# A change to a kernel

A Trainium2 kernel in Tile for eight cores. Each change is traced through the code before it is run; then its result is given, and at the end why.

## The inputs

From the reference program:

~~~python
kernel_name = 'mk_decoder_postln_d1_seqx_r8_d47cce'
~~~

The reference program's inputs, by name, type and shape, before any split over the cores:

~~~text
x: bfloat16 [16, 128, 256]
ctx_512: bfloat16 [16, 128, 64]
L0_xattn_Wq: bfloat16 [256, 256]
L0_xattn_Wkv_expand: bfloat16 [512, 64]
L0_xattn_Wout: bfloat16 [256, 256]
L0_ffn_gate_w: bfloat16 [256, 32]
L0_ffn_w_gate: bfloat16 [32, 256, 96]
L0_ffn_w_up: bfloat16 [32, 256, 96]
L0_ffn_w_down: bfloat16 [32, 96, 256]
~~~

## The kernel

This version passes the check below.

~~~python
import ml_dtypes
import numpy as np
import concourse.bass as bass
from concourse import mybir
from concourse.masks import make_identity
BF = mybir.dt.bfloat16
F32 = mybir.dt.float32
ALU = mybir.AluOpType
ACTF = mybir.ActivationFunctionType
AX = mybir.AxisListType
PSUM = bass.MemoryType.PSUM
EPS = 1e-5
def input_shard_spec():
    return {
        "x": (("core_a", "core_b", "hbm"), None, None),
        "ctx_512": (("core_a", "core_b", "hbm"), None, None),
    }
def _token_of_partition():
    p = np.arange(128)
    return (p // 64) * 64 + 2 * (p % 32) + (p // 32) % 2
def _pack(parts):
    off, cols, n = {}, [], 0
    for k, v in parts.items():
        off[k] = (n, v.shape[1])
        n += v.shape[1]
        cols.append(v)
    return np.concatenate(cols, 1).astype(ml_dtypes.bfloat16), off
def _constants():
    tok = _token_of_partition()
    p = np.arange(128)
    vone = np.repeat(p[:, None] // 32 == np.arange(4)[None, :], 2, 1).astype(float)
    wrong = np.zeros((128, 2, 4, 2))
    for half in range(2):
        wrong[:, :, :, half] = (1e30 * (tok % 2 != half))[:, None, None]
    tri = np.zeros((128, 129))
    tri[:, :128] = tok[:, None] < tok[None, :]
    tri[:, 128] = 1.0
    sel = np.zeros((128, 4, 128))
    for g in range(4):
        sel[p % 32 == g, g] = 1.0
    eb = np.zeros((128, 8, 4, 32))
    for e in range(32):
        eb[e, e // 4, e % 4] = 1.0
    first = {
        "vone": vone,
        "wrong": wrong.reshape(128, -1),
        "causal": np.where(p[None, :] > tok[:, None], -1e30, 0.0),
    }
    second = {
        "sel": sel.reshape(128, -1),
        "tri": tri,
        "eb": eb.reshape(128, -1),
    }
    hm = (p[:, None] // 16 % 2 == np.arange(2)[None, :]).astype(np.float32)
    return [_pack(q) for q in (first, second)], hm
def kernel(tc, ins, outs):
    nc = tc.nc
    out = outs[0]
    x, ctx = ins["x"], ins["ctx_512"]
    wq, wkv, wo = ins["L0_xattn_Wq"], ins["L0_xattn_Wkv_expand"], ins["L0_xattn_Wout"]
    gw, wgate, wup, wdown = (ins["L0_ffn_" + k] for k in ("gate_w", "w_gate", "w_up", "w_down"))
    ENG = mybir.EngineType
    packs, hm_np = _constants()
    cdram = [nc.inline_tensor(p, name=f"cpack{i}") for i, (p, _) in enumerate(packs)]
    hdram = nc.inline_tensor(hm_np, name="hpack")
    pref = np.zeros((8, 2, 16), np.float32)
    for r in range(8):
        for b in range(2):
            pref[r, b, : 2 * r + b] = 1.0
    pdram = nc.inline_tensor(pref.reshape(8, 32), name="ppack")
    with (
        tc.sbuf_pool(name="const", bufs=1) as cp,
        tc.psum_pool(name="ps", bufs=1) as pp,
    ):
        uid = [0]
        def bank(k, shape, dtype=F32):
            uid[0] += 1
            return pp.tile(shape, dtype, name=f"ps{uid[0]}", offset=2048 * k)
        def sb(shape, dtype, name):
            return cp.tile(shape, dtype, name=name)
        xn = [sb([128, 256], BF, f"xn{b}") for b in range(2)]
        xp = [sb([128, 256], BF, f"xp{b}") for b in range(2)]
        xv = [sb([128, 4, 256], BF, f"xv{b}") for b in range(2)]
        cpk = [sb(list(p.shape), BF, f"cpk{i}") for i, (p, _) in enumerate(packs)]
        ctxs = sb([128, 2, 64], BF, "ctxs")
        wkvn = sb([128, 4, 64], BF, "wkvn")
        wqn = sb([128, 2, 256], BF, "wqn")
        won = sb([128, 2, 256], BF, "won")
        gws = sb([128, 2, 32], BF, "gws")
        hm = sb([128, 2], F32, "hm")
        ident_t = sb([128, 128], BF, "ident")
        ident = ident_t[:]
        nc.sync.dma_start(out=xn[0][:], in_=x[0])
        nc.scalar.preload_act_table_set("natural_log_exp_and_others")
        make_identity(nc, ident)
        nc.gpsimd.dma_start(out=hm[:], in_=hdram[:, :])
        nc.sync.dma_start(out=xn[1][:], in_=x[1])
        nc.scalar.dma_start(out=ctxs[:], in_=ctx[:, :, :].rearrange("b s c -> s b c"))
        nc.scalar.dma_start(out=wkvn[:], in_=wkv[:, :].rearrange("(a p) c -> p a c", p=128))
        def load_xv(b):
            v = x[b].rearrange("(s j par) c -> j s (par c)", s=2, par=2)
            for m in range(4):
                nc.sync.dma_start(
                    out=xv[b][m * 32 : m * 32 + 32, :, :].rearrange("j (s p) c -> j s (p c)", s=2), in_=v
                )
        def load_xp(b, eng):
            for s in range(2):
                v = x[b, s * 64 : s * 64 + 64, :].rearrange("(i par) c -> par i c", par=2)
                eng.dma_start(out=xp[b][s * 64 : s * 64 + 64, :], in_=v)
        nc.sync.dma_start(out=cpk[0][:], in_=cdram[0][:, :])
        load_xv(0)
        load_xp(0, nc.gpsimd)
        nc.sync.dma_start(out=wqn[:], in_=wq[:, :].rearrange("(a p) c -> p a c", p=128))
        load_xv(1)
        load_xp(1, nc.gpsimd)
        nc.sync.dma_start(out=cpk[1][:], in_=cdram[1][:, :])
        nc.sync.dma_start(out=won[:], in_=wo[:, :].rearrange("(a p) c -> p a c", p=128))
        nc.sync.dma_start(out=gws[:], in_=gw[:, :].rearrange("(p c) e -> p c e", c=2))
        pid = nc.gpsimd.partition_id()
        prf = sb([32, 2, 16], F32, "prf")
        nc.gpsimd.dma_start(
            out=prf[:].rearrange("e b t -> e (b t)"),
            in_=pdram[bass.ds(pid, 1), :].to_broadcast([32, 32]),
        )
        wgs = sb([128, 2, 3072], BF, "wgs")
        wus = sb([128, 2, 3072], BF, "wus")
        wds = sb([128, 8, 3, 256], BF, "wds")
        for q in range(2):
            e0 = q * 16
            for ws, wd in ((wgs, wgate), (wus, wup)):
                for c in range(2):
                    nc.sync.dma_start(
                        out=ws[:, c, e0 * 96 : e0 * 96 + 1536].rearrange("p (e i) -> p e i", i=96),
                        in_=wd[e0 : e0 + 16].rearrange("e (p c) i -> c p e i", c=2)[c],
                    )
        nc.sync.dma_start(
            out=wds[:].rearrange("p t k h -> p t (k h)"),
            in_=wdown[:, :, :].rearrange("e i h -> (e i h)").rearrange("(t p f) -> p t f", t=8, p=128),
        )
        def C(i, name, p=128):
            o, w = packs[i][1][name]
            return cpk[i][:p, o : o + w]
        causal = C(0, "causal")
        identb = ident.unsqueeze(1).to_broadcast([128, 4, 128])
        causalb = causal.unsqueeze(1).to_broadcast([128, 4, 128])
        sel = C(1, "sel").rearrange("p (h k) -> p h k", h=4)
        eb = C(1, "eb", 32).rearrange("e (t f) -> e t f", t=8)
        mhalf = sb([128, 1], F32, "mhalf")
        nc.gpsimd.memset(mhalf[:], -0.5)
        epst = sb([128, 1], F32, "epst")
        nc.gpsimd.memset(epst[:], EPS)
        def layernorm(z, o, tag, on_act):
            st = sb([128, 6], F32, "st" + tag)
            nc.vector.bn_stats(st[:], z)
            ag = sb([128, 2], F32, "ag" + tag)
            nc.vector.bn_aggr(ag[:], st[:])
            rs = sb([128, 1], F32, "rs" + tag)
            if on_act:
                ln = sb([128, 1], F32, "ln" + tag)
                nc.scalar.activation(ln[:], ag[:, 1:2], ACTF.Ln, bias=epst[:])
                last_exp.append(nc.scalar.activation(rs[:], ln[:], ACTF.Exp, scale=-0.5))
            else:
                ve = sb([128, 1], F32, "ve" + tag)
                nc.vector.tensor_scalar(ve[:], ag[:, 1:2], EPS, None, ALU.add)
                nc.gpsimd.tensor_tensor(rs[:], ve[:], mhalf[:], ALU.pow)
            nc.vector.tensor_scalar(o, z, ag[:, 0:1], rs[:], ALU.subtract, ALU.mult)
        x1n = [None, None]
        last_exp = []
        def tokens(g):
            return slice(g // 2 * 64 + g % 2, g // 2 * 64 + g % 2 + 63, 2)
        def self_attention(b):
            k0 = 4 * b
            pxt = bank(k0, [128, 2, 128], BF)
            for c in range(2):
                nc.tensor.transpose(pxt[:, c, :], xn[b][:, c * 128 : c * 128 + 128], ident)
            xT = sb([128, 2, 128], BF, f"xT{b}")
            for par in range(2):
                nc.scalar.activation(
                    xT[:].rearrange("p c (i r) -> p c i r", r=2)[:, :, :, par],
                    pxt[:].rearrange("p c (i r) -> p c i r", r=2)[:, :, :, par],
                    ACTF.Copy,
                    scale=hm[:, par : par + 1],
                )
            s1 = bank(k0, [128, 4, 512])
            s1v = s1[:, :, 0:64].rearrange("p m (c j) -> p m c j", c=2)
            for c in range(2):
                for d in range(4):
                    for g in range(4):
                        m = (g + d) % 4
                        v = xT[m * 32 : m * 32 + 32, c, tokens(g)]
                        nc.tensor.matmul(
                            s1[g * 32 : g * 32 + 32, m, c * 32 : c * 32 + 32],
                            v,
                            v,
                            start=True,
                            stop=True,
                            tile_position=(m * 32, g * 32),
                        )
            m1 = sb([128, 4, 2], F32, f"m1{b}")
            nc.vector.tensor_reduce(m1[:], s1v, AX.X, ALU.max)
            s1s = sb([128, 2, 4, 32], F32, f"s1s{b}")
            nc.vector.tensor_tensor(
                s1s[:].rearrange("p c m j -> p m c j"),
                s1v,
                m1[:].unsqueeze(3).to_broadcast([128, 4, 2, 32]),
                ALU.subtract,
            )
            p1t = sb([128, 256], BF, f"p1t{b}")
            last_exp.append(
                nc.scalar.activation(p1t[:], s1s[:].rearrange("p c m j -> p (c m j)"), ACTF.Exp, scale=0.25)
            )
            ppt = bank(k0, [128, 2, 128], BF)
            for c in range(2):
                nc.tensor.transpose(ppt[:, c, :], p1t[:, c * 128 : c * 128 + 128], ident)
            pT = sb([128, 2, 128], BF, f"pT{b}")
            nc.scalar.copy(pT[:], ppt[:])
            o1 = bank(k0, [128, 4, 512])
            den = o1[:, 1, 256:272].rearrange("p (m c h) -> p m c h", m=4, c=2)
            nc.tensor.matmul(
                den.rearrange("p m c h -> p (m c h)"), ident, C(0, "wrong"), start=True, stop=False
            )
            for c in range(2):
                nc.tensor.matmul(den[:, :, c, :], pT[:, c, :], C(0, "vone"), start=False, stop=c == 1)
            for c in range(2):
                for d in range(4):
                    for g in range(4):
                        m = (g + d) % 4
                        nc.tensor.matmul(
                            o1[g * 32 : g * 32 + 32, m, c * 32 : c * 32 + 32],
                            pT[m * 32 : m * 32 + 32, c, g * 32 : g * 32 + 32],
                            xv[b][m * 32 : m * 32 + 32, g, c * 128 + m * 32 : c * 128 + m * 32 + 32],
                            start=True,
                            stop=True,
                            tile_position=(m * 32, g * 32),
                        )
            r1 = sb([128, 4, 4], F32, f"r1{b}")
            nc.vector.reciprocal(r1[:], den.rearrange("p m c h -> p m (c h)"))
            a1 = sb([128, 4, 4, 16], F32, f"a1{b}")
            nc.vector.tensor_tensor(
                a1[:],
                o1[:, :, 0:64].rearrange("p m (q f) -> p m q f", q=4),
                r1[:].unsqueeze(3).to_broadcast([128, 4, 4, 16]),
                ALU.mult,
            )
            z1 = sb([128, 256], F32, f"z1{b}")
            nc.vector.tensor_tensor(
                z1[:].rearrange("p (c m f) -> p c m f", c=2, m=4),
                a1[:].rearrange("p m (c h) f -> p c m (h f)", c=2),
                xp[b][:].rearrange("p (c m f) -> p c m f", c=2, m=4),
                ALU.add,
            )
            x1n[b] = sb([128, 256], BF, f"x1n{b}")
            layernorm(z1[:], x1n[b][:], f"1{b}", True)
        kb = sb([128, 2, 2, 2, 128], BF, "kb")
        vaug = sb([128, 2, 16, 17], BF, "va")
        nc.gpsimd.memset(vaug[:, :, :, 16:17], 1.0)
        negm = [sb([128, 128], BF, f"negm{b}") for b in range(2)]
        for b in range(2):
            nc.gpsimd.memset(negm[b][:], 0.0)
        wqT = sb([128, 2, 256], BF, "wqT")
        woT = sb([128, 2, 256], BF, "woT")
        kvT = {}
        def transposed_weight(wn, wt, k):
            pt = bank(k, [128, 2, 256], BF)
            for ic in range(2):
                for oc in range(2):
                    nc.tensor.transpose(
                        pt[:, ic, oc * 128 : oc * 128 + 128], wn[:, oc, ic * 128 : ic * 128 + 128], ident
                    )
            nc.scalar.copy(wt[:], pt[:])
        def prep_kv_weights():
            p0 = bank(4, [64, 2, 128], BF)
            for b in range(2):
                nc.tensor.transpose(p0[:, b, :], ctxs[:, b, :], ident)
            ctxT = sb([64, 256], BF, "ctxT")
            nc.scalar.copy(ctxT[:], p0[:].rearrange("p b k -> p (b k)"))
            p1 = bank(5, [64, 4, 128], BF)
            for a in range(4):
                nc.tensor.transpose(p1[:, a, :], wkvn[:, a], ident)
            wkvT = sb([64, 512], BF, "wkvT")
            nc.scalar.copy(wkvT[:], p1[:].rearrange("p a f -> p (a f)"))
            kvT["c"], kvT["w"] = ctxT, wkvT
        def prep_kv():
            ctxT, wkvT = kvT["c"], kvT["w"]
            pk = bank(6, [128, 2, 256])
            for oc in range(2):
                nc.tensor.matmul(
                    pk[:, oc, :], wkvT[:, oc * 128 : oc * 128 + 128], ctxT[:], start=True, stop=True
                )
            for half in range(2):
                nc.scalar.activation(
                    kb[:, :, half].rearrange("p o b k -> p o (b k)"),
                    pk[:],
                    ACTF.Copy,
                    scale=hm[:, half : half + 1],
                )
            pv = bank(7, [128, 2, 256])
            for b in range(2):
                nc.tensor.matmul(
                    pv[:, b, :], ctxT[:, b * 128 : b * 128 + 128], wkvT[:, 256:512], start=True, stop=True
                )
            nc.scalar.copy(
                vaug[:, :, :, 0:16].rearrange("p b h c -> p (b h) c"),
                pv[:].rearrange("p b (h c) -> p (b h) c", h=16),
            )
        x2n = [None, None]
        x2T = [sb([128, 2, 128], BF, f"x2T{b}") for b in range(2)]
        def cross_attention(b):
            k0 = 4 * b
            px1 = bank(k0, [128, 2, 128], BF)
            for c in range(2):
                nc.tensor.transpose(px1[:, c, :], x1n[b][:, c * 128 : c * 128 + 128], ident)
            x1T = sb([128, 2, 128], BF, f"x1T{b}")
            nc.scalar.copy(x1T[:], px1[:])
            pq = bank(k0 + 1, [128, 2, 128])
            for oc in range(2):
                for ic in range(2):
                    nc.tensor.matmul(
                        pq[:, oc, :],
                        wqT[:, ic, oc * 128 : oc * 128 + 128],
                        x1T[:, ic, :],
                        start=ic == 0,
                        stop=ic == 1,
                    )
            qT = sb([128, 2, 128], BF, f"qT{b}")
            nc.scalar.copy(qT[:], pq[:])
            s2 = [bank(k0 + r, [128, 2, 2, 128]) for r in range(4)]
            for r in (2, 3, 1, 0):
                nc.tensor.matmul(
                    s2[r][:].rearrange("p o h k -> p (o h) k"), ident, causalb, start=True, stop=False
                )
            for oc in range(2):
                for r in range(4):
                    rows = slice(r * 32, r * 32 + 32)
                    nc.tensor.matmul(
                        s2[r][:, oc],
                        qT[rows, oc, :],
                        kb[rows, oc, :, b, :],
                        start=False,
                        stop=oc == 1,
                        tile_position=(r * 32, 0),
                    )
            for r in range(4):
                nc.vector.tensor_reduce(
                    negm[b][:, r * 32 : r * 32 + 4].rearrange("p (o h) -> p o h", o=2),
                    s2[r][:],
                    AX.X,
                    ALU.max,
                    negate=True,
                )
            pm = bank(k0, [128, 128], BF)
            nc.tensor.transpose(pm[:], negm[b][:], ident)
            nmT = sb([128, 128], BF, f"nmT{b}")
            nc.vector.tensor_copy(nmT[:], pm[:])
            s3 = [bank(k0 + r, [128, 2, 2, 128]) for r in range(4)]
            order = (1, 2, 3, 0)
            for r in order:
                nc.tensor.matmul(
                    s3[r][:].rearrange("p o h q -> p (o h) q"), causal, identb, start=True, stop=False
                )
            for j in range(4):
                for r in order:
                    rows = slice(r * 32, r * 32 + 32)
                    nc.tensor.matmul(
                        s3[r][:, j // 2, j % 2, :],
                        kb[rows, j // 2, j % 2, b, :],
                        qT[rows, j // 2, :],
                        start=False,
                        stop=False,
                        tile_position=(r * 32, 0),
                    )
            for j in range(4):
                for r in order:
                    rows = slice(r * 32, r * 32 + 32)
                    nc.tensor.matmul(
                        s3[r][:, j // 2, j % 2, :],
                        sel[rows, j, :],
                        nmT[rows, :],
                        start=False,
                        stop=j == 3,
                        tile_position=(r * 32, 0),
                    )
            o2 = bank(k0 + 1, [128, 16, 17])
            for r in order:
                et = sb([128, 4, 128], BF, f"et{b}{r}")
                last_exp.append(
                    nc.scalar.activation(et[:], s3[r][:].rearrange("p o h q -> p (o h) q"), ACTF.Exp, scale=0.25)
                )
                for j in range(4):
                    head = j // 2 * 8 + 2 * r + j % 2
                    nc.tensor.matmul(
                        o2[:, head, :], et[:, j, :], vaug[:, b, head, :], start=True, stop=True
                    )
            r2 = sb([128, 16], F32, f"r2{b}")
            nc.vector.reciprocal(r2[:], o2[:, :, 16])
            a2 = sb([128, 16, 16], BF, f"a2{b}")
            nc.vector.tensor_tensor(
                a2[:], o2[:, :, 0:16], r2[:].unsqueeze(2).to_broadcast([128, 16, 16]), ALU.mult
            )
            pa = bank(k0 + 2, [128, 2, 128], BF)
            a2f = a2[:].rearrange("p h c -> p (h c)")
            for c in range(2):
                nc.tensor.transpose(pa[:, c, :], a2f[:, c * 128 : c * 128 + 128], ident)
            aT = sb([128, 2, 128], BF, f"aT{b}")
            nc.scalar.copy(aT[:], pa[:])
            po = bank(k0 + 3, [128, 256])
            for c in range(2):
                nc.tensor.matmul(po[:], aT[:, c, :], woT[:, c, :], start=c == 0, stop=c == 1)
            z2 = sb([128, 256], F32, f"z2{b}")
            nc.vector.tensor_tensor(z2[:], po[:], x1n[b][:], ALU.add)
            x2 = sb([128, 256], BF, f"x2_{b}")
            layernorm(z2[:], x2[:], f"2{b}", b == 0)
            x2n[b] = x2
            px2 = bank(k0 + 2, [128, 2, 128], BF)
            for c in range(2):
                nc.tensor.transpose(px2[:, c, :], x2[:].rearrange("t (p c) -> t c p", c=2)[:, c, :], ident)
            nc.scalar.copy(x2T[b][:], px2[:])
        cnt = sb([32, 2], F32, "cnt")
        pos = [None, None]
        ms = sb([128, 2, 32], BF, "ms")
        mx = sb([128, 2, 8], F32, "mx")
        lm = sb([128, 2, 32], F32, "lm")
        wt_sb = sb([32, 2, 128], BF, "wtt")
        def router(b):
            k0 = 4 * b
            pb = bank(k0 + 3, [128, 512])
            pl = pb[:, 0:32]
            for c in range(2):
                nc.tensor.matmul(pl, x2T[b][:, c, :], gws[:, c, :], start=c == 0, stop=c == 1)
            lg = sb([128, 32], F32, f"lg{b}")
            nc.vector.tensor_copy(lg[:], pl)
            nc.vector.max(mx[:, b], lg[:])
            rep = sb([128, 32], F32, f"rep{b}")
            nc.vector.match_replace(rep[:], mx[:, b], lg[:], -3e38)
            nc.vector.tensor_tensor(ms[:, b], rep[:], lg[:], ALU.not_equal)
            pps = pb[0:32, 256:385]
            nc.tensor.matmul(pps, ms[:, b], C(1, "tri"), start=True, stop=True)
            nc.vector.tensor_copy(cnt[:, b : b + 1], pps[:, 128:129])
            pos[b] = sb([32, 128], F32, f"pos{b}")
            nc.scalar.copy(pos[b][:], pps[:, 0:128])
            nc.vector.tensor_scalar(lm[:, b], lg[:], mx[:, b, 0:1], None, ALU.subtract)
        def router_weights():
            th = sb([128, 2, 32], F32, "th")
            after_exp(nc.scalar.activation(th[:], lm[:], ACTF.Tanh, scale=0.5))
            dn = sb([128, 2, 32], F32, "dn")
            nc.vector.tensor_scalar(dn[:], th[:], -1.0, 1.0, ALU.mult, ALU.add)
            rd = sb([128, 2, 32], F32, "rd")
            nc.vector.reciprocal(rd[:], dn[:])
            ee = sb([128, 2, 32], F32, "ee")
            nc.vector.scalar_tensor_tensor(ee[:], th[:], 1.0, rd[:], ALU.add, ALU.mult)
            em = sb([128, 2, 32], F32, "em")
            nc.vector.tensor_tensor(em[:], ee[:], ms[:], ALU.mult)
            es = sb([128, 2], F32, "es")
            nc.vector.tensor_reduce(es[:], em[:], AX.X, ALU.add)
            er = sb([128, 2], F32, "er")
            nc.vector.reciprocal(er[:], es[:])
            wr = sb([128, 2, 32], BF, "wr")
            nc.vector.tensor_tensor(
                wr[:], em[:], er[:].unsqueeze(2).to_broadcast([128, 2, 32]), ALU.mult
            )
            pw = bank(6, [32, 2, 128], BF)
            for b in range(2):
                nc.tensor.transpose(pw[:, b, :], wr[:, b, :], ident)
            nc.scalar.copy(wt_sb[:], pw[:])
        def after_exp(i):
            tc.add_manual_dep(
                i.ins,
                last_exp[-1].ins.name,
                mybir.DependencyInfo(mybir.DependencyClass.NoSync, mybir.DependencyReason.DATA),
                reason="one table switch",
            )
        def wslice(w, t, k, c):
            return w[:, c, t * 384 + k : t * 384 + k + 382 : 3]
        h2 = [sb([128, 8, 3, 128], BF, f"h2_{b}") for b in range(2)]
        h3 = [sb([128, 8, 3, 128], BF, f"h3_{b}") for b in range(2)]
        silu_n = [0]
        def experts_up(b):
            h2f = h2[b][:].rearrange("p t k f -> p (t k f)")
            for j in range(6):
                kg, ku = ((0, 1), (2, 3))[silu_n[0] % 2]
                silu_n[0] += 1
                pg = bank(kg, [128, 4, 128])
                pu = bank(ku, [128, 4, 128])
                for w, pt in ((wgs, pg), (wus, pu)):
                    for a in range(4):
                        t, k = divmod(4 * j + a, 3)
                        for c in range(2):
                            nc.tensor.matmul(
                                pt[:, a, :], wslice(w, t, k, c), x2T[b][:, c, :], start=c == 0, stop=c == 1
                            )
                sg = sb([128, 512], BF, f"sg{b}{j}")
                i = nc.scalar.activation(sg[:], pg[:].rearrange("p a f -> p (a f)"), ACTF.Silu)
                after_exp(i)
                nc.vector.tensor_tensor(
                    h2f[:, j * 512 : j * 512 + 512], sg[:], pu[:].rearrange("p a f -> p (a f)"), ALU.mult
                )
        wbs = sb([128, 8, 256], BF, "wbs")
        def exchange_counts():
            call = sb([32, 8, 2], F32, "call")
            with tc.collective(replica_groups=[list(range(8))], shared_outs=[call[:]], sems=1) as cc:
                (recv,) = cc.sems
                inc = cc.remote_dma_broadcast_einops(
                    call[:], cnt[:], remote_sem=recv, repeat="R p f -> S p R f"
                )
                cc.wait_inc(recv, inc, acquire=[call[:]])
            cm = sb([32, 2, 16], F32, "cm")
            nc.vector.tensor_tensor(
                cm[:],
                call[:].rearrange("e r b -> e (r b)").unsqueeze(1).to_broadcast([32, 2, 16]),
                prf[:],
                ALU.mult,
            )
            base = sb([32, 2], F32, "base")
            nc.vector.tensor_reduce(base[:], cm[:], AX.X, ALU.add)
            thr = sb([32, 2], F32, "thr")
            nc.vector.tensor_scalar(thr[:], base[:], -1.0, 1024.0, ALU.mult, ALU.add)
            wtf = sb([32, 2, 128], BF, "wtf")
            for b in range(2):
                nc.vector.scalar_tensor_tensor(
                    wtf[:, b, :], pos[b][:, 0:128], thr[:, b : b + 1], wt_sb[:, b, :], ALU.is_lt, ALU.mult
                )
            for tt in range(4):
                pwb = bank(4 + tt % 2, [128, 2, 256])
                for a in range(2):
                    nc.tensor.matmul(
                        pwb[:, a, :],
                        eb[:, 2 * tt + a, :],
                        wtf[:].rearrange("e b s -> e (b s)"),
                        start=True,
                        stop=True,
                    )
                nc.scalar.copy(wbs[:, 2 * tt : 2 * tt + 2, :], pwb[:])
        ov = out[:, :, :].rearrange("(r b) (s i par) c -> b s par i r c", b=2, s=2, par=2)
        def experts_down(b):
            py = bank(6 + b, [128, 256])
            for tt in range(4):
                nc.vector.tensor_tensor(
                    h3[b][:, 2 * tt : 2 * tt + 2],
                    h2[b][:, 2 * tt : 2 * tt + 2],
                    wbs[:, 2 * tt : 2 * tt + 2, b * 128 : b * 128 + 128]
                    .unsqueeze(2)
                    .to_broadcast([128, 2, 3, 128]),
                    ALU.mult,
                )
                for t in (2 * tt, 2 * tt + 1):
                    for k in range(3):
                        nc.tensor.matmul(
                            py[:],
                            h3[b][:, t, k, :],
                            wds[:, t, k, :],
                            start=t == 0 and k == 0,
                            stop=t == 7 and k == 2,
                        )
            return py
        def finish(b, py):
            mine = sb([128, 256], BF, f"mine{b}")
            z3 = sb([128, 256], F32, f"z3{b}")
            nc.vector.tensor_tensor(z3[:], py[:], x2n[b][:], ALU.add)
            layernorm(z3[:], mine[:], f"3{b}", False)
            every = sb([128, 8, 256], BF, f"every{b}")
            with tc.collective(replica_groups=[list(range(8))], shared_outs=[every[:]], sems=1) as cc:
                (recv,) = cc.sems
                inc = cc.remote_dma_broadcast_einops(
                    every[:], mine[:], remote_sem=recv, repeat="R p f -> S p R f"
                )
                cc.wait_inc(recv, inc, acquire=[every[:]])
            for s in range(2):
                for par in range(2):
                    g = 2 * s + par
                    nc.sync.dma_start(out=ov[b, s, par], in_=every[g * 32 : g * 32 + 32])
        self_attention(0)
        prep_kv_weights()
        prep_kv()
        transposed_weight(wqn, wqT, 6)
        self_attention(1)
        transposed_weight(won, woT, 7)
        cross_attention(0)
        cross_attention(1)
        router(0)
        router(1)
        router_weights()
        experts_up(0)
        exchange_counts()
        experts_up(1)
        py0 = experts_down(0)
        py1 = experts_down(1)
        finish(0, py0)
        finish(1, py1)
~~~

## The check

Each version is built for the chip and then run in the instruction-level simulator with its race detector on. The run must end, and the outputs must be finite and agree with the reference within bounds. A version can fail by a data race, a semaphore race, a deadlock, NaN or inf, wrong values, a read of memory that it has not written, or a refusal by the build. The simulator fills memory that was never written with NaN and refuses most reads of bytes that still belong to an earlier tile. Tile gives a tile its slot at its first write; tiles of one tag take their slots in the order in which the code first writes them, while other ready work may be reordered; a deadlock over slots is found when the kernel is built. The race detector takes semaphore waits and drains, with what follows from them, as order. Queue order serves between TensorE's matmuls and transposes, except in the row-tile case below; on another engine it does not order a compute instruction's write after an earlier compute instruction's read, whatever the distance. It also counts as data races, when nothing orders them, two engines on one PSUM bank and 32-partition quadrant, reads included; two matmuls from different row tiles of one tiling mode into one bank and quadrant; and two Pool instructions in which different Q7 cores both read or both write the same 16 partitions, the cores being counted from each operand's start partition. A wait on an engine's compute instruction covers its earlier compute instructions. Most reads of SBUF or PSUM bytes last written under another tensor's name are refused, padding included.

## Change 1, to the kernel above

~~~diff
--- before.py
+++ after.py
@@ -41,10 +41,12 @@
     eb = np.zeros((128, 8, 4, 32))
     for e in range(32):
         eb[e, e // 4, e % 4] = 1.0
+    causal = np.where(p[None, :] > tok[:, None], -1e30, 0.0)
+    turned = np.stack([np.roll(causal, -32 * d, axis=0) for d in range(4)], 1)
     first = {
         "vone": vone,
         "wrong": wrong.reshape(128, -1),
-        "causal": np.where(p[None, :] > tok[:, None], -1e30, 0.0),
+        "turned": turned.reshape(128, -1),
     }
     second = {
         "sel": sel.reshape(128, -1),
@@ -140,9 +142,7 @@
         def C(i, name, p=128):
             o, w = packs[i][1][name]
             return cpk[i][:p, o : o + w]
-        causal = C(0, "causal")
-        identb = ident.unsqueeze(1).to_broadcast([128, 4, 128])
-        causalb = causal.unsqueeze(1).to_broadcast([128, 4, 128])
+        turned = C(0, "turned").rearrange("p (d k) -> p d k", d=4)
         sel = C(1, "sel").rearrange("p (h k) -> p h k", h=4)
         eb = C(1, "eb", 32).rearrange("e (t f) -> e t f", t=8)
         mhalf = sb([128, 1], F32, "mhalf")
@@ -325,10 +325,18 @@
             qT = sb([128, 2, 128], BF, f"qT{b}")
             nc.scalar.copy(qT[:], pq[:])
             s2 = [bank(k0 + r, [128, 2, 2, 128]) for r in range(4)]
-            for r in (2, 3, 1, 0):
-                nc.tensor.matmul(
-                    s2[r][:].rearrange("p o h k -> p (o h) k"), ident, causalb, start=True, stop=False
-                )
+            for g in range(4):
+                for r in (2, 3, 1, 0):
+                    m = (r + g) % 4
+                    rows = slice(m * 32, m * 32 + 32)
+                    nc.tensor.matmul(
+                        s2[r][g * 32 : g * 32 + 32].rearrange("p o h k -> p (o h) k"),
+                        ident[rows, rows],
+                        turned[rows, (g - m) % 4].unsqueeze(1).to_broadcast([32, 4, 128]),
+                        start=True,
+                        stop=False,
+                        tile_position=(m * 32, g * 32),
+                    )
             for oc in range(2):
                 for r in range(4):
                     rows = slice(r * 32, r * 32 + 32)
@@ -354,10 +362,18 @@
             nc.vector.tensor_copy(nmT[:], pm[:])
             s3 = [bank(k0 + r, [128, 2, 2, 128]) for r in range(4)]
             order = (1, 2, 3, 0)
-            for r in order:
-                nc.tensor.matmul(
-                    s3[r][:].rearrange("p o h q -> p (o h) q"), causal, identb, start=True, stop=False
-                )
+            for d in range(4):
+                for r in order:
+                    g = (r + d) % 4
+                    rows = slice(g * 32, g * 32 + 32)
+                    nc.tensor.matmul(
+                        s3[r][:].rearrange("p o h q -> p (o h) q")[:, :, rows],
+                        turned[rows, 0],
+                        ident[rows, rows].unsqueeze(1).to_broadcast([32, 4, 32]),
+                        start=True,
+                        stop=False,
+                        tile_position=(g * 32, 0),
+                    )
             for j in range(4):
                 for r in order:
                     rows = slice(r * 32, r * 32 + 32)
~~~

### Trace

1. The diff, in order.
   - `_constants`: "causal" leaves pack 0. "turned" enters it with shape [128, 4, 128], where plane d is causal rolled by -32*d rows.
   - `kernel`: `causal`, `identb` and `causalb` go. `turned` is a view of `cpk[0]` with shape [128, 4, 128].
   - `cross_attention`, s2 seed: four full-array matmuls become sixteen 32x32 ones into banks k0..k0+3, with row tile m = (r+g)%4 and column tile g.
   - `cross_attention`, s3 seed: four full-array matmuls become sixteen with K=32 and M=128. They write 32-column strips of banks k0..k0+3 from row tile g = (r+d)%4.

2. Pack 0. Its columns were 8 + 16 + 128 = 152 and become 8 + 16 + 512 = 536. That adds 384 bf16 columns, 768 bytes per partition, a small growth. `cpk[0]` takes its shape from `packs`, and `nc.sync.dma_start(out=cpk[0][:], in_=cdram[0][:, :])` writes the whole of it. Every byte of `turned` is therefore written under the name cpk0, and Tile makes the readers wait for that DMA. No reader of the removed names remains. Closed.

3. Does `turned` hold the right rows for s2? `np.roll(causal, -32*d, axis=0)` gives turned[p, d] = causal[(p + 32d) % 128]. The s2 seed reads rows of block m at d = (g-m)%4, which is causal block g.
   - First trip, g=0, r=2: m=2, d=2, and rows 64..95 hold causal 0..31.
   - Middle trip, g=2, r=3: m=1, d=1, and rows 32..63 hold causal 64..95.
   - Last trip, g=3, r=0: m=3, d=0, and rows 96..127 hold causal 96..127.

   With `ident[rows, rows]`, a 32x32 identity, as stationary operand, quadrant g of s2[r] receives causal block g, repeated four times over the free dimension. That is 4*128 = 512 fp32 columns, one bank. Both operands start at partition m*32 and the output at g*32, matching `tile_position=(m * 32, g * 32)`. The values are right.

4. Written-bits in s2. Each (r, g) pair occurs once, so each bank and quadrant gets one `start=True`. The Trainium skill's PSUM page states that such a matmul clears the bits of the whole 2 KiB bank, but only on the quadrants written. Quadrant 1's start therefore leaves quadrant 0's bits alone. After sixteen matmuls all bits of the four banks are set, and the `start=False` products from `qT[rows, oc, :]` add to the mask.

5. Row tiles in s2. Could two row tiles of one mode meet in one bank and quadrant? Among the seeds, bank k0+r takes row tile (r+g)%4 only in quadrant g, so no quadrant sees two. The products that follow use row tile r with M=128, a 32x128 tile, while the seeds are 32x32 tiles. The check names tiles of one tiling mode, and these are two modes. Nothing printed makes that pair a fault under the check's wording.

6. The s3 seed, operands first. Stationary `turned[rows, 0]` is causal rows of block g, K=32 and M=128. Moving is `ident[rows, rows]` broadcast to [32, 4, 32]. The output is s3[r] on all 128 partitions, columns g*32..g*32+31 of each of four heads, 128 columns. The product at [key, head, query] is causal[query, key], the right mask for that strip. The operands are legal and the values of each strip alone are right.

7. Which row tiles reach bank k0+1 in s3 (r=1)?
   - d=0: g=1, row tile 1, columns 32..63 of each head.
   - d=1: g=2, row tile 2, columns 64..95.
   - d=2: g=3, row tile 3, columns 96..127.
   - d=3: g=0, row tile 0, columns 0..31.

   All four have K=32 and M=128, so they share one tiling mode, and every one writes all four quadrants of the bank. The s2 seeds split quadrants among row tiles; these split columns, which does not separate them. The other banks see the same rotation.

8. Does anything order d=0 against d=1 in bank k0+1? Between them come r=2 (row tile 2), r=3 and r=0, all TensorE matmuls with no read of PSUM in between. All four use one s3[r] tile. Tile gives two TensorE instructions on one tile queue order only, and the check accepts queue order except across row tiles of one tiling mode in one bank and quadrant. The Trainium skill's PSUM page says different row tiles may not access one bank at the same time, that software must synchronise them, and that two such writes raise the collision. The staggering puts three matmuls between the two writes, but it adds neither a wait nor a drain. The pair is unordered.

9. Does the race repeat afterwards? The products use `kb[rows, j // 2, j % 2, b, :]` with row tile r, again K=32 and M=128. Bank k0+1 gets row tile 1 after seeds from row tiles 2, 3 and 0. The same conflict recurs there, for both b=0 and b=1. The old seed used the whole 128-row array, so no second row tile of that mode touched an s3 bank.

10. Written-bits in s3, as a second matter. Each of the four seeds in a bank has `start=True`, and each clears the bits of the whole bank over all four quadrants. After d=3 only the last strip, g = (r+3)%4, keeps set bits; for r=1 that is columns 0..31 of each head. The first `start=False` product finds the other 96 columns of each head clear and overwrites the mask there. The `sel` products then add to a score without the causal term. On a chip three quarters of the queries would attend to later keys: finite values, but wrong ones.

11. Weighing. Steps 2 to 5 find no fault in the pack or in s2. Two faults sit in the s3 seed. The row-tile conflict arises at the second seed in bank k0+1, because in the written order the two seeds follow each other on one queue with no wait that covers the first, and the race detector meets it during the run. The forecast is a data race on the s3 banks, with wrong values behind it.

Verdict before the run: it fails with a data race (chance of passing: 3 in 100).

### Result

The version failed with a data race.

~~~text
concourse.bass_interp.WorkerRaceCondition: Worker process crashed during simulation: 1 (exit code 1), 2 (exit code 1), 3 (exit code 1), 4 (exit code 1), 5 (exit code 1), 6 (exit code 1), 7 (exit code 1), 8 (exit code 1)
Worker 1 raised bass_rust.PsumBankConflict: PSUM bank conflict (core 0): PE WRITE(ps23_469) and the earlier PE WRITE(ps23_469) both use PSUM bank 1, partitions 0-31, and nothing orders them: the earlier instruction is PE instruction #404 and engine PE is only synchronized with PE instructions through #400. PSUM collision: two Tensor Engine matmuls from different row tiles (stationary operands at SBUF partitions 32 and 64, tiling mode 32x128) write the same PSUM bank quadrant (partitions 0-127 and 0-127) without ordering. The PE array runs different row tiles of one tiling mode concurrently; on [cut]
Prior Instruction I-472 :  PE Matmult wait:S[DVE_88]>=18 out=[dt.float32@ps23_469_set+32:[[512, 128], [128, 4], [1, 32]]] in=[dt.bfloat16@ident_114_set+4128:[[128, 32], [0, 4], [1, 32]], dt.bfloat16@cpk0_106_set+17176:[[536, 32], [1, 128]]] start_tensor_calc=True stop_tensor_calc=False tile_size=(32, 128) tile_position=(32, 0) ldweights=False  layer=timed_kernel
Current Instruction I-476 :  PE Matmult out=[dt.float32@ps23_469_set+64:[[512, 128], [128, 4], [1, 32]]] in=[dt.bfloat16@ident_114_set+8256:[[128, 32], [0, 4], [1, 32]], dt.bfloat16@cpk0_106_set+34328:[[536, 32], [1, 128]]] start_tensor_calc=True stop_tensor_calc=False tile_size=(32, 128) tile_position=(64, 0) ldweights=False  layer=timed_kernel
Prior Instruction Traceback:
File "kernel.py", line 593, in kernel
cross_attention(0)
File "kernel.py", line 369, in cross_attention
nc.tensor.matmul(
~~~

## Trying a fix

Step 8, on step 7's rotation, found this: I-472 and I-476 are bank 1's d=0 and d=1 seeds, row tiles 32 and 64, columns 32 and 64, mode 32x128. The repair keeps bank r on row tile r, covering step 9, and starts once per bank, covering step 10.

~~~diff
--- before.py
+++ after.py
@@ -363,15 +363,14 @@
             s3 = [bank(k0 + r, [128, 2, 2, 128]) for r in range(4)]
             order = (1, 2, 3, 0)
-            for d in range(4):
+            for g in range(4):
                 for r in order:
-                    g = (r + d) % 4
-                    rows = slice(g * 32, g * 32 + 32)
-                    nc.tensor.matmul(
-                        s3[r][:].rearrange("p o h q -> p (o h) q")[:, :, rows],
-                        turned[rows, 0],
+                    rows = slice(r * 32, r * 32 + 32)
+                    nc.tensor.matmul(
+                        s3[r][:].rearrange("p o h q -> p (o h) q")[:, :, g * 32 : g * 32 + 32],
+                        turned[rows, (g - r) % 4],
                         ident[rows, rows].unsqueeze(1).to_broadcast([32, 4, 32]),
-                        start=True,
+                        start=g == 0,
                         stop=False,
-                        tile_position=(g * 32, 0),
+                        tile_position=(r * 32, 0),
                     )
             for j in range(4):
~~~

Seeds and products of bank r now share row tile r, where queue order serves. Plane (g - r) % 4 at rows r gives causal block g. Only g=0 clears the bank's bits; the other three strips find theirs clear, overwrite and set them, so all 512 columns keep the mask. No space is added. The remaining risk is that the start=False strips depend on queue order behind the g=0 seed and on exact written-bits. Chance of passing: 88 in 100.

The patched version passed the check.

The passing run confirms that the seeds and products of each s3 bank pass from a single row tile, and that the mask survives with `start=g == 0`. It tests both together and neither alone, and the patched version was not run on a chip. The patch cures the fault without an added wait. All sixteen K=32 seeds stay; only the rotation of row tiles within a bank is given up.

## Why change 1 failed

The deciding rule is in the message and in the Trainium skill's PSUM page: different row tiles of one mode may not write one bank and quadrant without synchronisation, and queue order is not that. Before the change each s3 seed used the whole array, and the products of a bank all came from one row tile.

A chip is exposed too: the skill page measured such writes raising error 1004 at four or more fp32 columns per matmul, and these write 128.

The trace in hindsight. Steps 7 and 8 decided it, and the failure bears them out. Step 9's later conflict with the products was not reached, nor was step 10's lost mask, a second fault behind the race; recounted, three of the four strips do lose their bits for r=1. The patched version removes both, with one row tile and one `start=True` per s3 bank. Step 5 left the 32x32 seeds of s2 beside the 32x128 products on the check's wording; the patched version keeps that arrangement in s2 and passes the simulator, which settles nothing for a chip.

To carry over. When a full-array PSUM matmul is split into row tiles, list for each bank and 32-partition quadrant which row tiles of one tiling mode write it; disjoint columns and a few matmuls in between do not separate them. Check also that a later `start=True` does not clear an earlier strip's bits.
